# A change to a kernel

A Trainium2 kernel in raw Bass. Each change is traced through the code before it is run; then its result is given, and at the end why.

## The inputs

From the reference program:

~~~python
kernel_name = 'mk_vit_tower_d2_tok_img768_r4_e3bd7b'
~~~

The reference program's inputs, by name, type and shape:

~~~text
x: float32 [128, 3, 64, 64]
L0_tok_proj_weight: float32 [192, 3, 32, 32]
L0_tok_proj_bias: float32 [192]
L0_tok_pinv: float32 [256, 1024]
L0_attn_Wq: float32 [192, 192]
L0_attn_bq: float32 [192]
L0_attn_Wk: float32 [192, 192]
L0_attn_bk: float32 [192]
L0_attn_Wv: float32 [192, 192]
L0_attn_bv: float32 [192]
L0_attn_rel_table: float32 [255, 192]
L0_attn_Wpk: float32 [192, 192]
L0_attn_bpk: float32 [192]
L0_attn_Wpq: float32 [192, 192]
L0_attn_bpq: float32 [192]
L0_attn_Wo: float32 [192, 192]
L0_attn_bo: float32 [192]
L0_ffn_gate_weight: float32 [8, 192]
L0_ffn_gate_bias: float32 [8]
L0_ffn_w1: float32 [8, 128, 192]
L0_ffn_w2: float32 [8, 192, 128]
L0_ffn_w3: float32 [8, 128, 192]
L0_ffn_sw1: float32 [128, 192]
L0_ffn_sw2: float32 [192, 128]
L0_ffn_sw3: float32 [128, 192]
L1_attn_w_qkv: float32 [192, 576]
L1_attn_b_qkv: float32 [576]
L1_attn_w_proj: float32 [192, 192]
L1_attn_b_proj: float32 [192]
L1_ffn_Wr: float32 [192, 8]
L1_ffn_W1: float32 [8, 192, 768]
L1_ffn_b1: float32 [8, 768]
L1_ffn_W2: float32 [8, 768, 192]
L1_ffn_b2: float32 [8, 192]
~~~

## The kernel

This version passes the check below. Parts that the changes do not touch are left out, as marked.

~~~python
from contextlib import ExitStack
import concourse.bass as bass
from concourse import mybir
F32 = mybir.dt.float32
BF16 = mybir.dt.bfloat16
ALU = mybir.AluOpType
ACT = mybir.ActivationFunctionType
AX = mybir.AxisListType
RMAX = bass.bass_isa.ReduceOp.max
P = 128
IMAGES, CHANS, SIDE, PATCH, OLD = 128, 3, 64, 16, 32
S = (SIDE // PATCH) ** 2
T = IMAGES * S
NT = T // P
IPT = P // S
BLK = 512
NB = T // BLK
TPB = BLK // P
E = 192
EH = E // 2
H, D = 12, 16
HG = H // 2
# ... lines 23 to 29 left out
SLOT_TILES = (2 * T + NE1 * (P - 1)) // P
# ... lines 31 to 36 left out
def ds(start, size):
    return bass.ds(start, size)
def wait(eng, semaphore, count):
    if isinstance(count, int) and count <= 0:
        return
    eng.wait_ge(semaphore, count)
def wait_alone(eng, semaphore, count, passed):
    wait(eng, semaphore, count)
    if not isinstance(count, int):
        eng.sem_inc(passed, 1)
def in_slot(t, u):
    return 8 * (t - u) + 16
def steps(eng, n, stages):
# ... lines 50 to 63 left out
def tower(nc, a, out):
    ctx = ExitStack()
    with ctx:
        def sb(name, shape, dt=F32):
            return ctx.enter_context(nc.sbuf_tensor(name, shape, dt))
        early = ctx.enter_context(ExitStack())
        early_sems = []
        def sem(name):
            return ctx.enter_context(nc.semaphore(name))
        def early_sem(name):
            early_sems.append(early.enter_context(nc.semaphore(name)))
            return early_sems[-1]
        h = sb("h", [P, NT, E])
# ... lines 77 to 83 stand in the diff
        hmask16 = sb("hmask16", [EH, HG], BF16)
        lower4 = sb("lower4", [P, GROUPS * GROUPS])
        lower8 = sb("lower8", [P, 64])
        upper = sb("upper", [P, P])
# ... lines 88 to 93 stand in the diff
        place = sb("place", [P, 2, NT])
        place_i = sb("place_i", [P, 2, NT], mybir.dt.uint32)
        load_e = sb("load_e", [P, 4, NE1])
        of_tile = sb("of_tile", [P, SLOT_TILES])
        of_tile_i = sb("of_tile_i", [P, SLOT_TILES], mybir.dt.int32)
# ... lines 99 to 134 left out
        xn = sb("xn", [P, 2, E])
# ... lines 136 to 151 left out
        stats = sb("stats", [P, 8, NT])
# ... lines 153 to 158 left out
        def halves(buf, width=T):
            return buf[0:EH, :].rearrange("p (g t) -> p g t", g=2)
        xnT_v = halves(xnT)
        qT_v, kT_v, sT_v = halves(qT), halves(kT), halves(sT)
        pinv_v = big[:, 0:OC * 256].rearrange("p (o k) -> p o k", o=OC)
        pw_v = big[:, OC * 256:OC * 256 + OC * CHANS * E].rearrange("p (o k) -> p o k", o=OC)
# ... lines 165 to 170 stand in the diff
        wqkv32 = big[0:EH, 0:6 * E].rearrange("p (c n) -> p c n", c=2)
        wproj32 = big[0:EH, 6 * E:8 * E].rearrange("p (c n) -> p c n", c=2)
        wqkv16 = big[0:EH, 8 * E:11 * E].bitcast(BF16).rearrange("p (c n) -> p c n", c=2)
        wproj16 = big[0:EH, 11 * E:12 * E].bitcast(BF16).rearrange("p (c n) -> p c n", c=2)
        wround = big[0:EH, 12 * E:18 * E].rearrange("p (c n) -> p c n", c=2)
        w1_all = qks[0:EH + 1, :].rearrange("p (e c f) -> p e c f", e=NE1, c=2)
        w2_all = weights[:, 0:NE1 * FC * E].rearrange("p (e c n) -> p e c n", e=NE1, c=FC)
# ... lines 178 to 184 stand in the diff
        hidden0 = qT[:, 0:3 * 512].rearrange("p (u t) -> p u t", u=3)
        silu0 = qT[:, 3 * 512:6 * 512].rearrange("p (u t) -> p u t", u=3)
        pairs = big[:, 0:NT * 64]
        ties = big[:, NT * 64:2 * NT * 64]
        x16 = scores[:, :, :].bitcast(BF16)
# ... lines 190 to 197 stand in the diff
        passed = sem("passed")
        def moments_of(dve, t, u, steps_done, written, written_count):
            wait_alone(dve, written, written_count, passed)
            nc.vector.bn_stats(moments[:, u, :], h[:, ds(t, 1), :].rearrange("p a e -> p (a e)"))\
                .then_inc(steps_done, 1)
            wait_alone(dve, steps_done, 2 * t + 1, passed)
# ... lines 204 to 216 left out
        consts = early_sem("consts")
        x_loaded = [early_sem(f"x_loaded{u}") for u in range(2)]
        tokw = [early_sem(f"tokw{i}") for i in range(4)]
        wtok_ps = early_sem("wtok_ps")
        wtok_done = early_sem("wtok_done")
        pos_ps = early_sem("pos_ps")
        pos_sb = early_sem("pos_sb")
        pos_bd = early_sem("pos_bd")
        cleared = early_sem("cleared")
        LOADS = [(ident, "ident"), (hmask, "hmask"), (lower4, "lower4"), (lower8, "lower8"),
                 (wpk, "L0_attn_Wpk"), (wpq, "L0_attn_Wpq"), (relr, "rel_reversed"), (relf, "rel"),
# ... lines 228 to 233 stand in the diff
        xload = ctx.enter_context(nc.sbuf_tensor("xload", [P, 2, KC * P], F32))
        def load_x(sp, t, u):
            sp.dma_start(xload[:, u, :], a["x"][ds(t, 1), :, :].rearrange("a p k -> p (a k)")).then_inc(x_loaded[u], 16)
        def whole(buf):
            return buf[tuple(slice(None) for _ in buf.shape)]
        with nc.Block() as block:
            @block.sync
            def _(sp):
                pinv_d = a["L0_tok_pinv"]
                pw_d = a["L0_tok_proj_weight"]
                for i in range(4):
                    sp.dma_start(pinv_v[:, 2 * i:2 * i + 2, :], pinv_d[:, 2 * i:2 * i + 2, :]).then_inc(tokw[i], 16)
                    sp.dma_start(pw_v[:, 2 * i:2 * i + 2, :], pw_d[:, 2 * i:2 * i + 2, :]).then_inc(tokw[i], 16)
                for t in range(2):
                    load_x(sp, t, t)
            @block.gpsimd
            def _(pool):
                nc.gpsimd.memset(eps[:, :], EPS).then_inc(cleared, 1)
                nc.gpsimd.memset(ones16[:, :], 1.0).then_inc(cleared, 1)
                nc.gpsimd.memset(rounding[:, 0:1], ROUND).then_inc(cleared, 1)
                nc.gpsimd.memset(rounding[:, 1:2], -ROUND).then_inc(cleared, 1)
                nc.gpsimd.memset(comb[:, :, :], 1.0).then_inc(cleared, 1)
                nc.gpsimd.memset(stats[:, :, :], 0.0).then_inc(cleared, 1)
            @block.scalar
            def _(act):
                for buf, name in LOADS:
                    act.dma_start(whole(buf), a[name]).then_inc(consts, 16)
                for buf, name in ROWS:
                    act.dma_start(buf[:, :], a[name].partition_broadcast(P)).then_inc(consts, 16)
                act.wait_ge(consts, 16 * len(LOADS + ROWS))
                for n in range(4):
                    act.wait_ge(pos_ps, 4)
                    nc.scalar.activation(pos[:, n // 2, n % 2, :], bank[6][0:EH, 32 * n:32 * n + REL],
                                         ACT.Identity, bias=colb[:, 2 + n // 2, n % 2:n % 2 + 1]).then_inc(pos_sb, 1)
                nc.scalar.activation(ident16[:, :], ident[:, :], ACT.Copy).then_inc(pos_sb, 1)
                nc.scalar.activation(hmask16[:, :], hmask[:, :], ACT.Copy).then_inc(pos_sb, 1)
                nc.scalar.activation(upper16[:, :], upper[:, :], ACT.Copy).then_inc(pos_sb, 1)
# ... lines 271 to 289 left out
            def _(dve):
                for k in range(KC):
                    dve.wait_ge(wtok_ps, k + 1)
                    nc.vector.tensor_copy(wtok[:, k, :], bank[k][:, 0:E]).then_inc(wtok_done, 1)
                for n in range(4):
                    dve.wait_ge(pos_sb, n + 1)
                    dest = (pkbd, pqbd)[n // 2]
                    nc.vector.tensor_tensor(
# ... lines 298 to 304 stand in the diff
            "qk_ps", "v_ps", "qk_sb", "v_sb", "kbd_done", "s_ps", "s_sb"))
        v_stored = [sem(f"v_stored{u}") for u in range(2)]
        with nc.Block() as block:
            @block.sync
            def _(sp):
                def load(t, u):
                    wait(sp, embedded, t - 1)
                    load_x(sp, t, u)
                for t in range(2, 4):
                    load(t, t % 2)
                with sp.Fori(4, NT - 1, 2) as t:
                    for u in range(2):
                        load(t + u, u)
            @block.gpsimd
            def _(pool):
                def store(t, u):
                    pool.wait_ge(v_sb, t + 1)
                    pool.dma_start(by_key(v_scr, t), vt[:, u, :]).then_inc(v_stored[u], 16)
                steps(pool, NT, [(store, 0)])
                for u in range(2):
                    pool.wait_ge(v_stored[u], 8 * NT)
            @block.tensor
            def _(pe):
                def transpose(t, u):
                    pe.wait_ge(xn1, t + 1)
                    wait(pe, xt1, t)
                    for c in range(2):
                        mm = nc.tensor.transpose(bank[2][0:EH, c * P:(c + 1) * P], xn[:, u, c * EH:(c + 1) * EH],
                                                 ident[:, :])
                    mm.then_inc(tr1, 1)
                def embed(t, u):
                    pe.wait_ge(x_loaded[u], in_slot(t, u))
# ... lines 337 to 367 left out
            def _(act):
# ... lines 369 to 386 left out
                steps(act, NT, [(copy_s, 5), (copy_qk, 3), (copy_x, 2), (deviation, 0)])
            @block.vector
            def _(dve):
                def norm(t, u):
                    wait(dve, tr1, t - 1)
                    normalise(dve, t, u, sdev1, inv1, xn1, xn[:, u, :])
                def residual(t, u):
                    dve.wait_ge(embedded, t + 1)
                    nc.vector.tensor_tensor(h[:, ds(t, 1), :].rearrange("p a e -> p (a e)"), bank[u][:, 0:E],
                                            tokb[:, :], ALU.add).then_inc(h_done, 1)
                    moments_of(dve, t, u, ln1, h_done, t + 1)
                def values(t, u):
                    dve.wait_ge(v_ps, t + 1)
                    wait(dve, v_stored[u], in_slot(t, u) - 16)
                    nc.vector.tensor_tensor(vt[:, u, :], bank[4][:, 0:E], bv[:, :], ALU.add).then_inc(v_sb, 1)
                def keys(t, u):
                    wait(dve, s_ps, t - 1)
                    dve.wait_ge(qk_sb, 4 * t + 4)
                    for g in range(2):
                        nc.vector.tensor_tensor(
                            kbd[:, u, g, :].rearrange("p (b m j) -> p b m j", b=IPT, m=HG),
                            kT_v[:, g, ds(t * P, P)].rearrange("p (b j) -> p b j", b=IPT).unsqueeze(2)
                            .broadcast_to([EH, IPT, HG, S]),
                            hmask[:, :].unsqueeze(1).unsqueeze(3).broadcast_to([EH, IPT, HG, S]),
                            ALU.mult).then_inc(kbd_done, 1)
                steps(dve, NT, [(keys, 4), (values, 3), (norm, 1), (residual, 0)])
        ki_done, t2_ps, t2_sb, qs_done, d_ps, p_done, pt_ps, pt_sb, sm = (early_sem(n) for n in (
            "ki_done", "t2_ps", "t2_sb", "qs_done", "d_ps", "p_done", "pt_ps", "pt_sb", "sm"))
        ss_done, exp_done, share_done = early_sem("ss_done"), early_sem("exp_done"), early_sem("share_done")
        stage = kbd[:, :, :, :].rearrange("p u g k -> p (u g k)")[:, 0:16 * P]\
            .rearrange("p (u i k g b) -> p u i k g b", u=2, i=2, k=2, g=2)
        def at_position(buf, i):
            return buf.rearrange("p g (b i) -> p g b i", i=S)[:, :, :, ds(i, 1)].rearrange("p g b i -> p g (b i)")
# ... lines 420 to 433 stand in the diff
                steps(pool, S, [(keys, 0)])
                def queries(n, u):
                    if isinstance(n, int) and n < 2:
# ... lines 437 to 441 left out
                steps(pool, S // 2, [(queries, 0)])
            @block.tensor
            def _(pe):
                def key_terms(j, u):
                    pe.wait_ge(ki_done, j + 1)
                    wait_alone(pe, t2_sb, j - 1, passed)
# ... lines 448 to 451 left out
                steps(pe, S, [(key_terms, 0)])
                def query_terms(n, u):
                    pe.wait_ge(qs_done, 2 * n + 2)
                    pe.wait_ge(ss_done, 2 * n + 2)
                    wait_alone(pe, sm, 4 * n - 7, passed)
# ... lines 457 to 471 left out
                steps(pe, S // 2, [(query_terms, 1), (turn, 2)])
# ... lines 473 to 499 left out
            def _(dve):
# ... lines 501 to 505 left out
                def shift(n, u):
                    dve.wait_ge(d_ps, n + 1)
                    wait(dve, pt_ps, n - 1)
                    nc.vector.tensor_tensor(scores[:, u, :], bank[2 + u][:, 0:2 * E],
                                            t2[:, ds(2 * n, 2), :].rearrange("p i k -> p (i k)"),
                                            ALU.add).then_inc(sm, 1)
# ... lines 512 to 516 left out
                def share(n, u):
                    dve.wait_ge(exp_done, n + 1)
                    nc.vector.tensor_reduce(mass[:, u, :], by_head(scores[:, u, :]), AX.X, ALU.add).then_inc(sm, 1)
# ... lines 520 to 525 left out
        def tail_sems(tag):
            return {n: sem(n + tag) for n in (
                "moments", "sdev", "inverse", "xn", "turned", "xt", "gathered", "gate_ps", "gate_sb")}
        def tail_on_pe(pe, s, gate_w):
            def turn(t, u):
                pe.wait_ge(s["xn"], t + 1)
# ... lines 532 to 572 left out
        pv_ps, ot_sb, o_ps, h2 = (sem(n) for n in ("pv_ps", "ot_sb", "o_ps", "h2"))
        v_loaded = [sem(f"v_loaded{u}") for u in range(2)]
        vbd_done = [sem(f"vbd_done{g}") for g in range(2)]
        vrep = kT[0:EH, 0:2 * IPT * E].rearrange("p (u b e) -> p u b e", u=2, b=IPT)
        def spread_values(eng, t, u, g):
            eng.wait_ge(v_loaded[u], in_slot(t, u))
            wait(eng, pv_ps, t - 1)
            shape = [EH, IPT, HG, D]
# ... lines 581 to 584 left out
        with nc.Block() as block:
            @block.sync
            def _(sp):
                src = v_scr
                def load(t, u):
                    wait(sp, vbd_done[0], t - 1)
                    wait(sp, vbd_done[1], t - 1)
                    sp.dma_start(vrep[:, u, :, :],
                                 src[:, ds(t * IPT, IPT), :].unsqueeze(0).broadcast_to([HG, S, IPT, E]))\
                        .then_inc(v_loaded[u], 16)
                steps(sp, NT, [(load, 0)])
# ... lines 596 to 617 left out
            def _(act):
                def keep_o(t, u):
                    act.wait_ge(pv_ps, t + 1)
                    wait(act, o_ps, t - 1)
                    nc.scalar.activation(ot[:, u, :, :].rearrange("p g t -> p (g t)"), bank[u][0:EH, 0:2 * P],
                                         ACT.Copy).then_inc(ot_sb, 1)
                copy_x, deviation = tail_on_act(act, tail2)
                steps(act, NT, [(copy_x, 4), (keep_o, 1), (deviation, 2)])
            @block.gpsimd
            def _(pool):
                gather = tail_on_pool(pool, tail2)
                steps(pool, NT, [(gather, 4), (lambda t, u: spread_values(nc.gpsimd, t, u, 1), 0)])
            @block.vector
            def _(dve):
                def residual(t, u):
                    tile = h[:, ds(t, 1), :].rearrange("p a e -> p (a e)")
                    dve.wait_ge(o_ps, t + 1)
                    nc.vector.tensor_tensor(tile, bank[2 + u][:, 0:E], tile, ALU.add).then_inc(h2, 1)
                    dve.wait_ge(h2, 2 * t + 1)
                    nc.vector.tensor_tensor(tile, tile, bo[:, :], ALU.add).then_inc(h2, 1)
                    moments_of(dve, t, u, tail2["moments"], h2, 2 * t + 2)
                norm, keep_gate = tail_on_dve(dve, tail2)
                steps(dve, NT, [(keep_gate, 5), (norm, 3), (lambda t, u: spread_values(nc.vector, t, u, 0), 0),
                                (residual, 2)])
        r0, sig_done = sem("r0"), sem("sig_done")
        def ranks(link, value, n, lower, rank, eligible=None):
            shape = [P, NT, n, n]
# ... lines 645 to 657 left out
            def _(act):
                nc.scalar.activation(logits[:, :, :], logits[:, :, :], ACT.Sigmoid).then_inc(sig_done, 1)
# ... lines 660 to 688 left out
        h13_ps, silu_done, hid_done, y_ps, y_done = (sem(n) for n in (
            "h13_ps", "silu_done", "hid_done", "y_ps", "y_done"))
        EXP = NE0 + 1
        wq1_loaded, amw, prw, ln3 = (sem(n) for n in ("wq1_loaded", "amw", "prw", "ln3"))
# ... lines 693 to 703 left out
        with nc.Block() as block:
            @block.sync
            def _(sp):
                sp.dma_start(wqkv32, a["L1_attn_w_qkv"]).then_inc(wq1_loaded, 16)
                sp.dma_start(wproj32, a["L1_attn_w_proj"]).then_inc(wq1_loaded, 16)
            @block.gpsimd
            def _(pool):
                pool.wait_ge(amw, 3)
                nc.gpsimd.partition_all_reduce(peaks[:, WQ_:WP_ + 1], peak[:, WQ_:WP_ + 1], P, RMAX).then_inc(prw, 1)
# ... lines 713 to 741 left out
            def _(act):
                def one(blk):
                    for e in range(EXP):
                        n = blk * EXP + e
                        act.wait_ge(h13_ps, n + 1)
                        wait(act, hid_done, n - 2)
                        nc.scalar.activation(silu0[:, e % 3, :], bank[2 * (e % 3)][:, :], ACT.Silu)\
                            .then_inc(silu_done, 1)
                one(0)
                with act.Fori(1, NB, 1) as blk:
                    one(blk)
            @block.vector
            def _(dve):
# ... lines 755 to 760 left out
                def add(blk, e):
                    n = blk * EXP + e
                    for k in range(TPB):
# ... lines 764 to 766 left out
                        nc.vector.scalar_tensor_tensor(
                            tile, bank[6 + k // 2][:, (k % 2) * E:(k % 2 + 1) * E],
                            comb[:, ds(blk * TPB + k, 1), e:e + 1].rearrange("p a e -> p (a e)"), tile,
                            ALU.mult, ALU.add).then_inc(y_done, 1)
                def one(blk):
# ... lines 772 to 776 left out
                    for k in range(TPB):
                        t = blk * TPB + k
                        wait_alone(dve, y_done, 4 * (blk * EXP + EXP - 1) + k + 1, passed)
# ... lines 780 to 789 left out
        sdev3, inv3, xn3, am3, pr3, sc3 = (sem(n) for n in ("sdev3", "inv3", "xn3", "am3", "pr3", "sc3"))
        w1_loaded, w2_loaded = sem("w1_loaded"), sem("w2_loaded")
# ... lines 792 to 796 left out
        with nc.Block() as block:
            @block.scalar
            def _(act):
                load_w2(act, range(EARLY_W2))
                act.wait_ge(ln3, 2 * NT)
                nc.scalar.activation(sdevs[:, 0, :], meanvars[:, :, 1], ACT.Sqrt, bias=eps[:, 0:1]).then_inc(sdev3, 1)
            @block.vector
            def _(dve):
# ... lines 805 to 822 left out
                absmax(peak[:, X_:X_ + 1], xall.rearrange("p n e -> p (n e)")).then_inc(am3, 1)
# ... lines 824 to 827 left out
            def _(pool):
                for used in early_sems:
                    pool.sem_clear(used)
                pool.wait_ge(am3, 1)
                nc.gpsimd.partition_all_reduce(peaks[:, X_:X_ + 1], peak[:, X_:X_ + 1], P, RMAX).then_inc(pr3, 1)
        early.close()
        xr4, xi4, tr4, xt4, q_ps4, v_ps4, q_sb4, v_sb4, st4, pr4, am4, sc4 = (sem(n) for n in (
            "xr4", "xi4", "tr4", "xt4", "q_ps4", "v_ps4", "q_sb4", "v_sb4", "st4", "pr4", "am4", "sc4"))
        xt16 = xt[:, :, :, :].rearrange("p u c t -> p u (c t)").bitcast(BF16)
        with nc.Block() as block:
            @block.vector
            def _(dve):
                def quantise(t, u):
                    nc.vector.tensor_scalar(xn[:, u, :], xall[:, ds(t, 1), :].rearrange("p a e -> p (a e)"),
                                            qi[:, X_:X_ + 1], ROUND, ALU.mult, ALU.add).then_inc(xr4, 1)
# ... lines 843 to 846 left out
                def values(t, u):
                    tile = vall[:, ds(t, 1), :].rearrange("p a e -> p (a e)")
                    dve.wait_ge(v_ps4, t + 1)
                    nc.vector.scalar_tensor_tensor(tile, bank[4 + u][:, 0:E], prod[:, 0:1], bv1[:, :],
                                                   ALU.mult, ALU.add).then_inc(v_sb4, 1)
                    dve.wait_ge(v_sb4, t + 1)
                    absmax(stats[:, V_, ds(t, 1)], tile).then_inc(st4, 1)
                    dve.wait_ge(q_sb4, 4 * t + 4)
                    absmax(stats[0:EH, Q_, ds(t, 1)], qT_v[:, :, ds(t * P, P)]).then_inc(st4, 1)
                    absmax(stats[0:EH, K_, ds(t, 1)], kT_v[:, :, ds(t * P, P)]).then_inc(st4, 1)
                steps(dve, NT, [(quantise, 0), (values, 2)])
                dve.wait_ge(st4, 3 * NT)
                nc.vector.tensor_reduce(peak[:, Q_:V_ + 1], stats[:, Q_:V_ + 1, :], AX.X, ALU.max).then_inc(am4, 1)
# ... lines 860 to 863 left out
            def _(pool):
                pool.wait_ge(am4, 1)
                nc.gpsimd.partition_all_reduce(peaks[:, Q_:V_ + 1], peak[:, Q_:V_ + 1], P, RMAX).then_inc(pr4, 1)
# ... lines 867 to 905 left out
        qr5, q5, kr5, k5, v5, s_ps5, s_sb5, sc_ps5, sm5, exp5, p5, st5, am5, pr5, sc5 = (sem(n) for n in (
            "qr5", "q5", "kr5", "k5", "v5", "s_ps5", "s_sb5", "sc_ps5", "sm5", "exp5", "p5", "st5", "am5", "pr5",
            "sc5"))
        vr5 = sem("vr5")
        v_stored16 = [sem(f"v_stored16_{u}") for u in range(2)]
# ... lines 911 to 914 left out
        kbd5 = [sem(f"kbd5_{g}") for g in range(2)]
# ... lines 916 to 923 left out
        with nc.Block() as block:
            @block.gpsimd
            def _(pool):
                def store(t, u):
                    pool.wait_ge(v5, t + 1)
                    pool.dma_start(by_key(v_scr16, t), v16[:, u, :]).then_inc(v_stored16[u], 16)
                steps(pool, NT, [(lambda t, u: spread_keys(nc.gpsimd, t, u, 1), 1), (store, 1)])
                for u in range(2):
                    pool.wait_ge(v_stored16[u], 8 * NT)
                pool.wait_ge(am5, 1)
                nc.gpsimd.partition_all_reduce(peaks[:, P_:P_ + 1], peak[:, P_:P_ + 1], P, RMAX).then_inc(pr5, 1)
            @block.vector
            def _(dve):
# ... lines 937 to 957 left out
                def values(t, u):
                    nc.vector.tensor_scalar(xn[:, u, :], vall[:, ds(t, 1), :].rearrange("p a e -> p (a e)"),
                                            qi[:, V_:V_ + 1], ROUND, ALU.mult, ALU.add).then_inc(vr5, 1)
                    dve.wait_ge(vr5, t + 1)
                    wait(dve, v_stored16[u], in_slot(t, u) - 16)
# ... lines 963 to 1020 left out
        pr6, pi6, tr6, pt6, o_ps6, o_sb6, st6, am6, par6, sc6 = (sem(n) for n in (
            "pr6", "pi6", "tr6", "pt6", "o_ps6", "o_sb6", "st6", "am6", "par6", "sc6"))
        v16_loaded = [sem(f"v16_loaded{u}") for u in range(2)]
        vbd16_done = [sem(f"vbd16_done{g}") for g in range(2)]
        vrep16 = kT[0:EH, 0:IPT * E].bitcast(BF16).rearrange("p (u b e) -> p u b e", u=2, b=IPT)
        CELLS = IPT * EH
        def spread_values16(eng, t, u, g):
            eng.wait_ge(v16_loaded[u], in_slot(t, u))
# ... lines 1029 to 1034 left out
        with nc.Block() as block:
            @block.sync
            def _(sp):
                src = v_scr16
                def load(t, u):
                    wait(sp, vbd16_done[0], t - 1)
                    wait(sp, vbd16_done[1], t - 1)
                    sp.dma_start(vrep16[:, u, :, :],
                                 src[:, ds(t * IPT, IPT), :].unsqueeze(0).broadcast_to([HG, S, IPT, E]))\
                        .then_inc(v16_loaded[u], 16)
                steps(sp, NT, [(load, 0)])
            @block.vector
            def _(dve):
                def range_of(t, u):
                    dve.wait_ge(o_sb6, t + 1)
                    absmax(stats[0:EH, O_, ds(t, 1)], oT_v[:, :, ds(t * P, P)]).then_inc(st6, 1)
                steps(dve, NT, [(range_of, 4), (lambda t, u: spread_values16(nc.vector, t, u, 0), 0)])
                dve.wait_ge(st6, NT)
                nc.vector.tensor_reduce(peak[:, O_:O_ + 1], stats[:, O_, :], AX.X, ALU.max).then_inc(am6, 1)
                scales(dve, par6, sc6, O_, O_ + 1)
                nc.vector.tensor_scalar(prod[:, 3:4], qs[:, O_:O_ + 1], qs[:, WP_:WP_ + 1], None, ALU.mult)\
                    .then_inc(sc6, 1)
            @block.gpsimd
            def _(pool):
                steps(pool, NT, [(lambda t, u: spread_values16(nc.gpsimd, t, u, 1), 0)])
                pool.wait_ge(am6, 1)
                nc.gpsimd.partition_all_reduce(peaks[:, O_:O_ + 1], peak[:, O_:O_ + 1], P, RMAX).then_inc(par6, 1)
# ... lines 1062 to 1085 left out
            def _(act):
# ... lines 1087 to 1103 left out
                steps(act, NT, [(keep_o, 3), (keep_p, 1), (quantise, 0)])
        or7, oi7, w_ps7, h7 = (sem(n) for n in ("or7", "oi7", "w_ps7", "h7"))
        tail7 = tail_sems("7")
        with nc.Block() as block:
            @block.vector
            def _(dve):
                def residual(t, u):
                    tile = h[:, ds(t, 1), :].rearrange("p a e -> p (a e)")
                    dve.wait_ge(w_ps7, t + 1)
                    nc.vector.scalar_tensor_tensor(tile, bank[2 + u][:, 0:E], prod[:, 3:4], tile, ALU.mult, ALU.add)\
                        .then_inc(h7, 1)
                    dve.wait_ge(h7, 2 * t + 1)
                    nc.vector.tensor_tensor(tile, tile, bproj[:, :], ALU.add).then_inc(h7, 1)
                    moments_of(dve, t, u, tail7["moments"], h7, 2 * t + 2)
                norm, keep_gate = tail_on_dve(dve, tail7)
                steps(dve, NT, [(keep_gate, 6), (norm, 3), (residual, 1)])
            @block.tensor
            def _(pe):
                def project(t, u):
                    pe.wait_ge(oi7, t + 1)
                    wait(pe, h7, 2 * t - 2)
                    for g in range(2):
                        mm = nc.tensor.matmul(bank[2 + u][:, 0:E], x16[0:EH, u, g * P:(g + 1) * P], wproj16[:, g, :],
                                              start=(g == 0), stop=(g == 1))
                    mm.then_inc(w_ps7, 1)
                turn, gate = tail_on_pe(pe, tail7, gate1)
                steps(pe, NT, [(gate, 5), (turn, 4), (project, 1)])
            @block.scalar
            def _(act):
                load_w2(act, range(EARLY_W2, NE1))
                copy_x, deviation = tail_on_act(act, tail7)
                def quantise(t, u):
                    nc.scalar.activation(ot[:, u, :, :], oT_v[:, :, ds(t * P, P)], ACT.Identity,
                                         bias=rounding[0:EH, 0:1], scale=qi[0:EH, O_:O_ + 1]).then_inc(or7, 1)
                    act.wait_ge(or7, t + 1)
                    wait(act, w_ps7, t - 1)
                    nc.scalar.activation(x16[0:EH, u, 0:2 * P], ot[:, u, :, :].rearrange("p g t -> p (g t)"),
                                         ACT.Identity, bias=rounding[0:EH, 1:2]).then_inc(oi7, 1)
                steps(act, NT, [(copy_x, 4), (quantise, 0), (deviation, 2)])
            @block.gpsimd
# ... lines 1144 to 1150 stand in the diff
            def _(sp):
                for e in range(NE1):
# ... lines 1153 to 1160 stand in the diff
            @block.vector
            def _(dve):
                count = [0]
                def link(ins):
# ... lines 1165 to 1170 left out
                link(nc.vector.tensor_tensor(e[:, :, :], logits[:, :, :], small[:, :, 0:1].broadcast_to(shape8),
# ... lines 1172 to 1176 left out
                nc.vector.tensor_copy(small[:, 0, 0:1], small[:, 0, 0:1]).then_inc(chosen8, 1)
                link(nc.vector.scalar_tensor_tensor(e[:, :, :], rank[:, :, :], 2.0, e[:, :, :],
                                                    ALU.is_lt, ALU.mult))
                link(nc.vector.tensor_reduce(small[:, :, 0], e[:, :, :], AX.X, ALU.add))
                link(nc.vector.reciprocal(small[:, :, 1], small[:, :, 0]))
                link(nc.vector.tensor_tensor(comb[:, :, 0:NE1], e[:, :, :], small[:, :, 1:2].broadcast_to(shape8),
                                             ALU.mult))
                nc.vector.tensor_copy(small[:, 0, 0:1], small[:, 0, 0:1]).then_inc(comb8, 1)
                for k in range(2):
                    link(nc.vector.tensor_scalar(first[:, k, :, :], rank[:, :, :], float(k), None, ALU.is_equal))
                    link(nc.vector.tensor_tensor(chosen[:, :, :], first[:, k, :, :], comb[:, :, 0:NE1], ALU.mult))
                    link(nc.vector.tensor_reduce(weight[:, k, :], chosen[:, :, :], AX.X, ALU.add))
                count_e, tiles_e, before_e, end_e = (load_e[:, n, :] for n in range(4))
                dve.wait_ge(prefix8, 2)
                link(nc.vector.tensor_reduce(count_e, bank[5][:, 0:NT * NE1].rearrange("p (t e) -> p e t", t=NT),
                                             AX.X, ALU.add))
                link(nc.vector.tensor_scalar(tiles_e, count_e, P / 2 - 0.5, 1.0 / P, ALU.add, ALU.mult))
                link(nc.vector.tensor_scalar(tiles_e, tiles_e, ROUND, None, ALU.add))
                link(nc.vector.tensor_scalar(tiles_e, tiles_e, ROUND, None, ALU.subtract))
                square = pairs[:, 0:NE1 * NE1].rearrange("p (a b) -> p a b", a=NE1)
                link(nc.vector.tensor_tensor(square, lower8[:, :].rearrange("p (a b) -> p a b", a=NE1),
                                             tiles_e.unsqueeze(1).broadcast_to([P, NE1, NE1]), ALU.mult))
                link(nc.vector.tensor_reduce(before_e, square, AX.X, ALU.add))
                link(nc.vector.tensor_tensor(end_e, before_e, tiles_e, ALU.add))
                link(nc.vector.tensor_scalar(before_e, before_e, float(P), None, ALU.mult))
                link(nc.vector.tensor_tensor(rank[:, :, :], bank[4][:, 0:NT * NE1].rearrange("p (t e) -> p t e", t=NT),
                                             before_e.unsqueeze(1).broadcast_to(shape8), ALU.add))
# ... lines 1204 to 1206 left out
                nc.vector.tensor_copy(place_i[:, :, :], place[:, :, :]).then_inc(places, 1)
# ... lines 1208 to 1211 left out
                link(nc.vector.tensor_reduce(of_tile[:, :], over, AX.X, ALU.add))
                link(nc.vector.tensor_scalar(of_tile[:, :], of_tile[:, :], NE1 - 1.0, None, ALU.min))
                link(nc.vector.tensor_copy(of_tile_i[:, :], of_tile[:, :]))
                def add(t, u):
                    tile = h[:, ds(t, 1), :].rearrange("p a e -> p (a e)")
                    dve.wait_ge(b_ps8, t + 1)
                    nc.vector.tensor_tensor(tile, bank[2 + u][:, 0:E], tile, ALU.add).then_inc(b_sb8, 1)
                steps(dve, NT, [(add, 0)])
            @block.scalar
            def _(act):
# ... lines 1222 to 1224 left out
                def fetch(t, u):
                    wait(act, ct_ps8, t - 1)
                    nc.scalar.activation(combc[:, u, :], comb[:, ds(t, 1), 0:NE1].rearrange("p a e -> p (a e)"),
                                         ACT.Copy).then_inc(cc8, 1)
# ... lines 1229 to 1232 left out
                steps(act, NT, [(fetch, 0), (keep, 1)])
            @block.tensor
            def _(pe):
                pe.wait_ge(chosen8, 1)
# ... lines 1237 to 1239 left out
                nc.tensor.matmul(bank[4][:, 0:NT * NE1], upper16[:, :], chosen16[:, :], start=False, stop=True,
                                 skip_group_check=True).then_inc(prefix8, 1)
                nc.tensor.matmul(bank[5][:, 0:NT * NE1], ones16[:, :], chosen16[:, :], start=True, stop=True)\
                    .then_inc(prefix8, 1)
                def turn(t, u):
                    pe.wait_ge(cc8, t + 1)
# ... lines 1246 to 1249 left out
                    pe.wait_ge(ct_sb8, t + 1)
                    wait(pe, b_sb8, t - 1)
                    nc.tensor.matmul(bank[2 + u][:, 0:E], combT[:, u, :], b2r[:, :], start=True, stop=True)\
                        .then_inc(b_ps8, 1)
# ... lines 1254 to 1287 stand in the diff
                pe.wait_ge(w2_loaded, 16 * NE1)
                pe.wait_ge(ones_row, 2)
                def turn_x(t, u):
                    pe.wait_ge(xs_loaded[u], in_slot(t, u))
                    wait(pe, xt9, t - 1)
                    for c in range(2):
                        mm = nc.tensor.transpose(bank[4 + u][0:EH, c * P:(c + 1) * P],
                                                 xs[:, u, c * EH:(c + 1) * EH], ident[:, :])
                    mm.then_inc(tr9, 1)
                def up(t, u):
                    expert = pe.value_load(of_tile_i[0:1, ds(t, 1)], min_val=0, max_val=NE1 - 1)
                    wait_alone(pe, xt9, t + 1, passed)
                    for half in range(2):
                        wait(pe, (ra9, rd9)[half], t)
                        for c in range(2):
                            rows = EH + c
                            mm = nc.tensor.matmul(
                                bank[half][:, 0:FH], xsT[0:rows, u, c, :],
                                w1_all[0:rows, ds(expert, 1), c, half * FH:(half + 1) * FH]
# ... lines 1307 to 1317 left out
                def down(t, u):
                    expert = pe.value_load(of_tile_i[0:1, ds(t, 1)], min_val=0, max_val=NE1 - 1)
                    wait_alone(pe, ta9, t + 1, passed)
                    wait_alone(pe, td9, t + 1, passed)
                    wait_alone(pe, yc9, t - 1, passed)
# ... lines 1323 to 1327 left out
                steps(pe, SLOT_TILES, [(down, 4), (turn_h, 3), (up, 2), (turn_x, 1)])
            @block.scalar
            def _(act):
# ... lines 1331 to 1343 left out
                steps(act, SLOT_TILES, [(keep, 3), (relu, 2), (copy_x, 1)])
            @block.vector
            def _(dve):
# ... lines 1347 to 1355 left out
                def output(t, u):
                    dve.wait_ge(y9, t + 1)
                    wait(dve, y_stored[u], in_slot(t, u) - 16)
                    nc.vector.tensor_copy(y_out[:, u, :], bank[6 + u][:, 0:E]).then_inc(yc9, 1)
                steps(dve, SLOT_TILES, [(output, 4), (keep, 3), (relu, 2)])
# ... lines 1361 to 1378 stand in the diff
                    nc.vector.scalar_tensor_tensor(h[:, t, :], y_in[:, 1, t, :], weight[:, 1, t:t + 1], h[:, t, :],
                                                   ALU.mult, ALU.add).then_inc(out10, 1)
            @block.sync
            def _(sp):
                out_v = out.rearrange("(n p) e -> p n e", p=P)
                for b in range(NB):
                    sp.wait_ge(out10, TPB * (b + 1))
                    sp.dma_start(out_v[:, b * TPB:(b + 1) * TPB, :], h[:, b * TPB:(b + 1) * TPB, :])\
                        .then_inc(stored, 16)
                sp.wait_ge(stored, 16 * NB)
def kernel(**inputs):
    import numpy as np
# ... lines 1391 to 1393 left out
    i = {k: np.asarray(v) for k, v in inputs.items()}
    def rows(w):
        return w.reshape(2, EH, -1).transpose(1, 0, 2)
    def column(b):
        return b.reshape(-1, EH).T
    x = i["x"].reshape(IMAGES, CHANS, 4, PATCH, 4, PATCH).transpose(1, 3, 5, 0, 2, 4)
    x = x.reshape(KC, P, NT, P).transpose(2, 1, 0, 3).reshape(NT, P, KC * P)
    near = i["L0_attn_rel_table"][P - 1 - (S - 1):P - 1 + S]
    up = np.stack([np.concatenate([i["L0_ffn_" + w], i["L0_ffn_s" + w][None]]) for w in ("w1", "w3")])
    down = np.concatenate([i["L0_ffn_w2"], i["L0_ffn_sw2"][None]])
    p = np.arange(P)
    arrays = {
        "x": x,
        "L0_tok_pinv": i["L0_tok_pinv"].T.reshape(OC, P, PATCH * PATCH).transpose(1, 0, 2),
        "L0_tok_proj_weight": i["L0_tok_proj_weight"].reshape(E, CHANS, OC, P).transpose(3, 2, 1, 0)
        .reshape(P, OC, CHANS * E),
        "rel": rows(near.T), "rel_reversed": rows(near[::-1].T),
        "L0_attn_columns": np.stack([column(i["L0_attn_b" + n]) for n in ("q", "k", "pk", "pq")], 1),
        "L1_attn_columns": np.stack([column(i["L1_attn_b_qkv"][n * E:(n + 1) * E]) for n in range(2)], 1),
        "L1_attn_b_v": i["L1_attn_b_qkv"][2 * E:],
        "L0_ffn_gate_weight": rows(i["L0_ffn_gate_weight"].T), "L1_ffn_Wr": rows(i["L1_ffn_Wr"]),
        "L0_ffn_w13": up.reshape(2, NE0 + 1, INTER, 2, EH).transpose(4, 0, 1, 3, 2),
        "L0_ffn_w2": down.transpose(2, 0, 1),
        "L1_attn_w_qkv": rows(i["L1_attn_w_qkv"]), "L1_attn_w_proj": rows(i["L1_attn_w_proj"]),
        "L1_ffn_W1": i["L1_ffn_W1"].reshape(NE1, 2, EH, FF).transpose(0, 2, 1, 3).reshape(NE1, EH, 2 * FF),
        "L1_ffn_W2": i["L1_ffn_W2"].reshape(NE1, FC, P, E).transpose(0, 2, 1, 3).reshape(NE1, P, FC * E),
# ... lines 1420 to 1425 stand in the diff
        "lower8": np.broadcast_to(np.tril(np.ones((NE0, NE0), np.float32), -1).reshape(1, -1), (P, NE0 ** 2)),
    }
    for n in ("Wq", "Wk", "Wv", "Wo", "Wpk", "Wpq"):
        arrays["L0_attn_" + n] = rows(i["L0_attn_" + n])
    for n in ("L0_tok_proj_bias", "L0_attn_bv", "L0_attn_bo", "L1_attn_b_proj", "L0_ffn_gate_bias"):
        arrays[n] = i[n]
    arrays = {k: np.ascontiguousarray(v) for k, v in arrays.items()}
    nc = bacc.Bacc("TRN2", target_bir_lowering=False, num_devices=1)
    aps = {k: nc.dram_tensor("in_" + k, v.shape, mb.dt.from_np(v.dtype), kind="ExternalInput").ap()
           for k, v in arrays.items()}
    out = nc.dram_tensor("out", (T, E), mb.dt.float32, kind="ExternalOutput").ap()
    tower(nc, aps, out)
    r = run_bass_kernel_spmd(nc, [{"in_" + k: v for k, v in arrays.items()}], core_ids=[0])
    return r.results[0]["out"].reshape(IMAGES, S, E)
~~~

## The check

Each version is built for the chip and then run in the instruction-level simulator with its race detector on. The run must end, and the outputs must be finite and agree with the reference within bounds. A version can fail by a data race, a semaphore race, a deadlock, NaN or inf, wrong values, a read of memory that it has not written, or a refusal by the build. The simulator fills memory that was never written with NaN and refuses most reads of bytes that still belong to an earlier tile. The race detector takes semaphore waits and drains, with what follows from them, as order. Queue order serves between TensorE's matmuls and transposes, except in the row-tile case below; on another engine it does not order a compute instruction's write after an earlier compute instruction's read, whatever the distance. It also counts as data races, when nothing orders them, two engines on one PSUM bank and 32-partition quadrant, reads included; two matmuls from different row tiles of one tiling mode into one bank and quadrant; and two Pool instructions in which different Q7 cores both read or both write the same 16 partitions, the cores being counted from each operand's start partition. A wait on an engine's compute instruction covers its earlier compute instructions. Most reads of SBUF or PSUM bytes last written under another tensor's name are refused, padding included.

## Change 1, to the kernel above

~~~diff
--- before.py
+++ after.py
@@ -77,7 +77,7 @@
         xnT = sb("xnT", [P, 2 * T])
         qks = sb("qks", [P, 3 * 2 * T])
         qT, kT, sT = (qks[:, n * 2 * T:(n + 1) * 2 * T] for n in range(3))
-        big = sb("big", [P, 2 * T + S * E])
+        big = sb("big", [P, 2 * T + NT * (E + 1)])
         ident = sb("ident", [P, P])
         ident16 = sb("ident16", [P, P], BF16)
         hmask = sb("hmask", [EH, HG])
@@ -88,6 +88,9 @@
         upper16 = sb("upper16", [P, P], BF16)
         ones16 = sb("ones16", [P, P], BF16)
         slot_no = sb("slot_no", [P, SLOT_TILES])
+        token_no = sb("token_no", [P, NT])
+        rows_of = sb("rows_of", [P, SLOT_TILES])
+        row_i = sb("row_i", [P, 2], mybir.dt.uint32)
         chosen16 = sb("chosen16", [P, NT * NE1], BF16)
         first = sb("first", [P, 2, NT, NE1])
         weight = sb("weight", [P, 2, NT])
@@ -165,6 +168,7 @@
         pT_v = big[0:EH, 0:2 * T].rearrange("p (g t) -> p g t", g=2)
         t2 = big[:, 2 * T:2 * T + S * E].rearrange("p (i k) -> p i k", i=S)
         xall = t2
+        rows_x = big[:, 2 * T:2 * T + NT * (E + 1)].rearrange("p (n c) -> p n c", n=NT)
         vall = sT[:, 0:NT * E].rearrange("p (n e) -> p n e", n=NT)
         q16 = xnT[0:EH, 0:2 * P].bitcast(BF16).rearrange("p (u g t) -> p u g t", u=2, g=2)
         k16 = xnT[0:EH, 2 * P:4 * P].bitcast(BF16).rearrange("p (u g t) -> p u g t", u=2, g=2)
@@ -178,7 +182,7 @@
         hidden = big[:, 0:2 * FF].rearrange("p (u f) -> p u f", u=2)
         hiddenT = big[:, 2 * FF:4 * FF].rearrange("p (u f) -> p u f", u=2)
         y_out = big[:, 4 * FF:4 * FF + 2 * E].rearrange("p (u e) -> p u e", u=2)
-        xs = xn
+        xs = sb("xs", [P, 2, E + 1])
         xsT = big[0:EH + 1, 4 * FF + 2 * E:4 * FF + 2 * E + 4 * P].rearrange("p (u c t) -> p u c t", u=2, c=2)
         y_in = qks[:, 0:2 * NT * E].rearrange("p (k n e) -> p k n e", k=2, n=NT)
         oT_v = xnT_v
@@ -190,8 +194,8 @@
         vbd16 = vbd[:, :, :, :, :].rearrange("p u g b k -> p u (g b k)").bitcast(BF16)
         kbd16 = kbd[:, :, :, :].rearrange("p u g k -> p u (g k)").bitcast(BF16)
         v_scr = nc.dram_tensor("v_scratch", [S, IMAGES, E], F32, kind="Internal").ap()
-        x_slots = nc.dram_tensor("x_slots", [SLOT_TILES * P, E], F32, kind="Internal").ap()
-        y_slots = nc.dram_tensor("y_slots", [SLOT_TILES * P, E], F32, kind="Internal").ap()
+        x_slots = nc.dram_tensor("x_slots", [SLOT_TILES * P, E + 1], F32, kind="Internal").ap()
+        y_rows = nc.dram_tensor("y_rows", [2 * T + SLOT_TILES * P, E], F32, kind="Internal").ap()
         v_scr16 = nc.dram_tensor("v_scratch16", [S, IMAGES, E], BF16, kind="Internal").ap()
         def by_key(scratch, t):
             return scratch[:, ds(t * IPT, IPT), :].rearrange("j b e -> b j e")
@@ -228,6 +232,7 @@
                  (colb, "L0_attn_columns"), (wq, "L0_attn_Wq"), (wk, "L0_attn_Wk"), (wv, "L0_attn_Wv"),
                  (wo, "L0_attn_Wo"), (gate0, "L0_ffn_gate_weight"), (gate1, "L1_ffn_Wr"),
                  (bqk1, "L1_attn_columns"), (w13, "L0_ffn_w13"), (w2, "L0_ffn_w2"), (upper, "upper"), (slot_no, "slot_numbers"),
+                 (token_no, "token_numbers"),
                  (b2r, "L1_ffn_b2")]
         ROWS = [(tokb, "L0_tok_proj_bias"), (bv, "L0_attn_bv"), (bo, "L0_attn_bo"),
                 (bproj, "L1_attn_b_proj"), (bv1, "L1_attn_b_v"), (gbias, "L0_ffn_gate_bias")]
@@ -298,7 +303,7 @@
                         dest[:, n % 2, :, :],
                         pos[:, n // 2, n % 2, :].unsqueeze(1).broadcast_to([EH, HG, REL]),
                         hmask[:, :].unsqueeze(2).broadcast_to([EH, HG, REL]), ALU.mult).then_inc(pos_bd, 1)
-        slots_zero = early_sem("slots_zero")
+        slots_zero, zeros_ready = early_sem("slots_zero"), early_sem("zeros_ready")
         embedded, h_done, ln1, sdev1, inv1, xn1, tr1, xt1 = (early_sem(n) for n in (
             "embedded", "h_done", "ln1", "sdev1", "inv1", "xn1", "tr1", "xt1"))
         qk_ps, v_ps, qk_sb, v_sb, kbd_done, s_ps, s_sb = (early_sem(n) for n in (
@@ -420,14 +425,15 @@
         with nc.Block() as block:
             @block.sync
             def _(sp):
-                zeros = stats[:, :, :].rearrange("p a n -> p (a n)")
-                width = zeros.shape[1]
-                sp.dma_start(x_slots.rearrange("(p n) e -> p (n e)", p=P).rearrange("p (r c) -> p r c", c=width),
-                             zeros.unsqueeze(1).broadcast_to([P, SLOT_TILES * E // width, width]))\
+                sp.wait_ge(zeros_ready, 1)
+                sp.dma_start(x_slots[:, 0:E].rearrange("(n p) e -> p n e", p=P),
+                             xn[:, 0:1, :].broadcast_to([P, SLOT_TILES, E])).then_inc(slots_zero, 16)
+                sp.dma_start(x_slots[:, E:E + 1], a["idle_rows"], allow_slow_non_contiguous=True)\
                     .then_inc(slots_zero, 16)
-                sp.wait_ge(slots_zero, 16)
+                sp.wait_ge(slots_zero, 32)
             @block.gpsimd
             def _(pool):
+                nc.gpsimd.memset(xn[:, 0, :], 0.0).then_inc(zeros_ready, 1)
                 def keys(j, u):
                     wait(pool, t2_ps, j - 1)
                     nc.gpsimd.tensor_copy(stage[:, u, 0, 0, :, :], at_position(kT_v, j)).then_inc(ki_done, 1)
@@ -1144,7 +1150,7 @@
             def _(pool):
                 def keep_rows(t, u):
                     pool.wait_ge(tail7["xn"], t + 1)
-                    nc.gpsimd.tensor_copy(xall[:, ds(t, 1), :].rearrange("p a e -> p (a e)"), xn[:, u, :])\
+                    nc.gpsimd.tensor_copy(rows_x[:, ds(t, 1), 0:E].rearrange("p a e -> p (a e)"), xn[:, u, :])\
                         .then_inc(tail7["gathered"], 1)
                 steps(pool, NT, [(keep_rows, 0)])
             @block.sync
@@ -1153,8 +1159,8 @@
                     sp.dma_start(w1_all[0:EH, e, :, :].rearrange("p c f -> p (c f)"), a["L1_ffn_W1"][e, :, :])\
                         .then_inc(w1_loaded, 16)
                 sp.dma_start(w1_all[EH:EH + 1, :, 1, :], a["L1_ffn_b1"]).then_inc(w1_loaded, 16)
-        cc8, chosen8, prefix8, places, scattered = (sem(n) for n in (
-            "cc8", "chosen8", "prefix8", "places", "scattered"))
+        cc8, chosen8, prefix8, places, scattered, numbered = (sem(n) for n in (
+            "cc8", "chosen8", "prefix8", "places", "scattered", "numbered"))
         r8, exp8, comb8, ct_ps8, ct_sb8, b_ps8, b_sb8 = (sem(n) for n in (
             "r8", "exp8", "comb8", "ct_ps8", "ct_sb8", "b_ps8", "b_sb8"))
         with nc.Block() as block:
@@ -1254,34 +1260,52 @@
                 steps(pe, NT, [(turn, 0), (bias, 1)])
             @block.gpsimd
             def _(pool):
+                nc.gpsimd.tensor_copy(rows_x[:, :, E], token_no[:, :]).then_inc(numbered, 1)
                 pool.wait_ge(places, 1)
-                for t in range(NT):
-                    for k in range(2):
+                for k in range(2):
+                    pool.wait_ge(numbered, k + 1)
+                    for t in range(NT):
                         pool.indirect_dma_start(
                             out=x_slots, out_offset=bass.IndirectOffsetOnAxis(ap=place_i[:, k, t:t + 1], axis=0),
-                            in_=xall[:, t, :], in_offset=None).then_inc(scattered, 16)
-                pool.wait_ge(scattered, 16 * 2 * NT)
+                            in_=rows_x[:, t, :], in_offset=None).then_inc(scattered, 16)
+                    pool.wait_ge(scattered, 16 * NT * (k + 1))
+                    if k == 0:
+                        nc.gpsimd.tensor_scalar(rows_x[:, :, E], token_no[:, :], float(T), None, ALU.add)\
+                            .then_inc(numbered, 1)
         xs_loaded = [sem(f"xs_loaded{u}") for u in range(2)]
         y_stored = [sem(f"y_stored{u}") for u in range(2)]
         ones_row, tr9, xt9, up9, ra9, rd9, turn9, ta9, td9, y9, yc9 = (sem(n) for n in (
             "ones_row", "tr9", "xt9", "up9", "ra9", "rd9", "turn9", "ta9", "td9", "y9", "yc9"))
+        numbers_kept, row_ready = sem("numbers_kept"), sem("row_ready")
         FH = FF // 2
         with nc.Block() as block:
             @block.sync
             def _(sp):
                 def load(t, u):
                     wait(sp, tr9, t - 1)
+                    wait(sp, numbers_kept, t - 1)
                     sp.dma_start(xs[:, u, :], x_slots[ds(t * P, P), :]).then_inc(xs_loaded[u], 16)
-                def store(t, u):
-                    sp.wait_ge(yc9, t + 1)
-                    sp.dma_start(y_slots[ds(t * P, P), :], y_out[:, u, :]).then_inc(y_stored[u], 16)
-                steps(sp, SLOT_TILES, [(store, 5), (load, 0)])
-                for u in range(2):
-                    sp.wait_ge(y_stored[u], 8 * SLOT_TILES)
+                steps(sp, SLOT_TILES, [(load, 0)])
             @block.gpsimd
             def _(pool):
                 for u in range(2):
                     nc.gpsimd.memset(xsT[EH:EH + 1, u, :, :], 1.0).then_inc(ones_row, 1)
+                pool.wait_ge(ones_row, 2)
+                def keep_numbers(t, u):
+                    pool.wait_ge(xs_loaded[u], in_slot(t, u))
+                    nc.gpsimd.tensor_copy(rows_of[:, ds(t, 1)], xs[:, u, E:E + 1]).then_inc(numbers_kept, 1)
+                def send(t, u):
+                    pool.wait_ge(numbers_kept, t + 1)
+                    wait(pool, y_stored[u], in_slot(t, u) - 16)
+                    nc.gpsimd.tensor_copy(row_i[:, u:u + 1], rows_of[:, ds(t, 1)]).then_inc(row_ready, 1)
+                    wait_alone(pool, row_ready, t + 1, passed)
+                    wait_alone(pool, yc9, t + 1, passed)
+                    pool.indirect_dma_start(
+                        out=y_rows, out_offset=bass.IndirectOffsetOnAxis(ap=row_i[:, u:u + 1], axis=0),
+                        in_=y_out[:, u, :], in_offset=None).then_inc(y_stored[u], 16)
+                steps(pool, SLOT_TILES, [(send, 5), (keep_numbers, 1)])
+                for u in range(2):
+                    pool.wait_ge(y_stored[u], 8 * SLOT_TILES)
             @block.tensor
             def _(pe):
                 pe.wait_ge(w1_loaded, 16 * (NE1 + 1))
@@ -1361,18 +1385,17 @@
         fetched = [sem(f"fetched{b}") for b in range(NB)]
         sum10, out10, stored = sem("sum10"), sem("out10"), sem("stored")
         with nc.Block() as block:
-            @block.gpsimd
-            def _(pool):
-                for t in range(NT):
+            @block.scalar
+            def _(act):
+                for b in range(NB):
                     for k in range(2):
-                        pool.indirect_dma_start(
-                            out=y_in[:, k, t, :], out_offset=None, in_=y_slots,
-                            in_offset=bass.IndirectOffsetOnAxis(ap=place_i[:, k, t:t + 1], axis=0))\
-                            .then_inc(fetched[t // TPB], 16)
+                        rows = y_rows[k * T + b * BLK:k * T + (b + 1) * BLK, :]
+                        act.dma_start(y_in[:, k, b * TPB:(b + 1) * TPB, :], rows.rearrange("(n p) e -> p n e", p=P))\
+                            .then_inc(fetched[b], 16)
             @block.vector
             def _(dve):
                 for t in range(NT):
-                    dve.wait_ge(fetched[t // TPB], 16 * 2 * TPB)
+                    dve.wait_ge(fetched[t // TPB], 32)
                     nc.vector.scalar_tensor_tensor(h[:, t, :], y_in[:, 0, t, :], weight[:, 0, t:t + 1], h[:, t, :],
                                                    ALU.mult, ALU.add).then_inc(sum10, 1)
                     dve.wait_ge(sum10, t + 1)
@@ -1420,6 +1443,8 @@
         "L1_ffn_b1": i["L1_ffn_b1"][None], "L1_ffn_b2": i["L1_ffn_b2"],
         "upper": np.triu(np.ones((P, P), np.float32), 1),
         "slot_numbers": np.broadcast_to(np.arange(SLOT_TILES, dtype=np.float32), (P, SLOT_TILES)),
+        "token_numbers": np.arange(T, dtype=np.float32).reshape(NT, P).T,
+        "idle_rows": np.arange(2 * T, 2 * T + SLOT_TILES * P, dtype=np.float32)[:, None],
         "ident": np.eye(P, dtype=np.float32),
         "hmask": np.equal(np.arange(EH)[:, None] // D, np.arange(HG)[None]).astype(np.float32),
         "lower4": np.broadcast_to(np.tril(np.ones((GROUPS, GROUPS), np.float32), -1).reshape(1, -1), (P, GROUPS ** 2)),
~~~

### Trace

1. The hunks, in order.
- `big` widens from `2*T + S*E` to `2*T + NT*(E+1)` columns.
- New tensors `token_no` [128,16], `rows_of` [128,SLOT_TILES], `row_i` [128,2] uint32.
- New view `rows_x` [128,16,193] of `big` from column 4096.
- `xs` becomes its own tensor [128,2,193].
- `x_slots` gains column E; `y_slots` becomes `y_rows` with 2T + SLOT_TILES·P rows.
- `token_no` joins `LOADS`.
- New early semaphore `zeros_ready`.
- Zeroing of `x_slots` now reads `xn[:, 0, :]`, set by a Pool memset; a second DMA fills column E; `slots_zero` waits for 32.
- `keep_rows` writes `rows_x` instead of `xall`.
- New semaphore `numbered`.
- The scatter runs k-outer, with a number column written before each pass.
- Expert block: new `numbers_kept`, `row_ready`; the store moves to Pool as an indirect scatter into `y_rows`.
- The final fetch becomes plain DMAs from ACT; the wait on `fetched` is 32.
- Host arrays `token_numbers`, `idle_rows`.

2. Constants and space. S = 16, T = 2048, NT = 16, NB = 4, TPB = 4. `lower8` is [P,64] and is viewed with `a=NE1` as NE1×NE1, so NE1 = 8. SLOT_TILES = (4096 + 1016)//128 = 39. `big` goes from 7168 to 7184 columns, 64 bytes more. The other growth per partition is 64 + 156 + 8 + 1544 bytes, about 1.8 KiB in all. Most allocations are left out, so no total can be formed. Four semaphores are added.

3. `consts`. The wait is `16 * len(LOADS + ROWS)`, so it grows with the new entry. `token_no` is first read many blocks later. Shapes agree: `reshape(NT, P).T` is [128,16], and entry [p,n] is n·128+p, the output's `(n p)` order.

4. Zeroing. Is `xn[:, 0, :]` read before it is zero? SP waits `zeros_ready >= 1`, raised by the memset itself. Is it overwritten during the read? SP ends on `slots_zero >= 32`, the full count of both DMAs, and the printed lines of this block hold no other write of `xn`. The two DMAs write columns 0..191 and column 192, which are disjoint bytes. The source keeps partitions in dim 0 and repeats in a later dim, which a source may do. The column DMA has 4992 rows, 4992 = 16·312, so each engine gets about 312 descriptors, far under 65,535. `zeros_ready` is an early semaphore, cleared later with the others.

5. `rows_x` spans columns 4096..7183, exactly the end of `big`. `keep_rows` writes columns 0..191 of each of 16 rows. `xall` at the same bytes is last read, in the printed lines, by `quantise` blocks earlier. The bf16 weight views end at column 12E = 2304 and `ties` at 2048, below 4096. Column E is written by the copy that raises `numbered` to 1. Its last element, column 7183, is among the 16 new columns and is written before the k = 0 scatter, which waits `numbered >= 1`. All 193 columns are therefore written under `big`.

6. Scatter. For k = 0, 16 DMAs bring `scattered` to 256. Pool waits for `16 * NT * 1` = 256, the full count, before `tensor_scalar` rewrites column E with token + 2048. That wait orders the rewrite after the DMA reads. For k = 1, `numbered >= 2` orders the scatter after the rewrite, and the final wait is 512. Unfilled slots keep zeros and the idle number 4096 + row, at most 9087, inside the 9088 rows of `y_rows`. All row numbers are distinct and exact in fp32. The two Pool writes of column E are separated by waits and use all 128 partitions from partition 0.

7. Loads of `xs`. `in_slot(t,u)` = 8(t−u)+16: 16 for t = 0 and 1, 32 for t = 2, 320 for t = 38. Load t waits `tr9 >= t-1` and `numbers_kept >= t-1`. For t = 2 these cover `turn_x(0)` and `keep_numbers(0)`, the two readers of slot 0. For t = 38 they need 37, so tiles 0..36, the last earlier user of slot 0. One load per slot is in flight, so each `xs_loaded[u]` count is unambiguous. `turn_x` reads columns 0..191 only.

8. `send`. `numbers_kept >= t+1` orders the read of `rows_of[:, t]` after its write on the same engine. `y_stored[u] >= in_slot - 16` is 0 for t = 0 and 1, 16 for t = 2, 304 for t = 38 (19 earlier even tiles). It orders the write of `row_i[:, u]` after the DMA t−2 that read it. `row_ready >= t+1` and `yc9 >= t+1` precede the scatter. DVE `output` waits the same `y_stored` count before it rewrites `y_out[:, u]`. The copy is fp32 to uint32 between SBUF tensors, legal memory for GpSimd.

9. Deadlock? The body of `steps` is left out; taking the number as a lag, at step s Pool runs `send(s-5)` then `keep_numbers(s-1)`. `send(s-5)` needs `output(s-5)`, run at DVE step s−1. That needs `down(s-5)` at PE step s−1, after `turn_x(s-3)` at PE step s−2. That needs load s−3, which needs `numbers_kept >= s-4`, tiles up to s−5, done at Pool step s−4. `output(s-5)` also needs `send(s-7)`, two Pool steps earlier. No cycle forms.

10. `passed`. PE raises it in `wait_alone` in this block, and Pool now does too. No printed line waits on it, so the added increments meet no wait.

11. The tail wait of the expert block is `pool.wait_ge(y_stored[u], 8 * SLOT_TILES)` = 312. With 39 tiles, even tiles number 20 and give 320 on `y_stored[0]`; odd tiles number 19 and give 304 on `y_stored[1]`. A wait for 312 on slot 1 could never pass. The passing code holds the same constant on SP with the same store counts, so it would have hung with 39. The value from step 2 must be wrong for the use here: lines 31 to 36, after the definition, are left out, and the passing run requires an even count. With 40 tiles both slots reach 320 = 8·40, and the new code issues one 16-increment per tile exactly as the removed store did. Corrected for 40: the last tile is 39 on slot 1, `in_slot` = 320, `y_rows` has 9216 rows, the largest idle number is 9215, and 5120 = 16·320. Steps 4 to 9 hold with these numbers.

12. Final fetch. Each `fetched[b]` gets two DMAs, and DVE waits 32, the full count. Rows 0..4095 of `y_rows` are each written once, since every token has one place for k = 0 and one for k = 1. Row k·2048 + n·128 + p lands in `y_in[p, k, n]`, matching `weight[:, k, t]`. The removed SP waits on `y_stored` reappear on Pool before the block ends, so the scatters land before ACT reads.

13. Weighing. No fault follows from the printed lines. The riskiest new access is the rewrite of `row_i[:, u]` while a scatter may read it, closed by `wait(pool, y_stored[u], in_slot(t, u) - 16)`. Next is the rewrite of column E, closed by the wait for 256 on `scattered`. Remaining risk lies in SBUF space, the strided column DMA and the left-out `steps`. The version should pass.

Verdict before the run: it passes the check (chance of passing: 66 in 100).

### Result

The version passed the check.

## Why change 1 passed

A near version failed with a data race:

~~~text
RaceCondition: Serialization hazard (Pool instruction with Q7 core 0 writing SBUF partitions 96-111 then Pool instruction with Q7 core 6 writing SBUF partitions 96-111): the earlier instruction is Pool instruction #203 and engine Pool is only synchronized with Pool instructions through #201 when the current instruction issues; two Q7 cores both reading, or both writing, the same 16 SBUF partitions at the same time can corrupt data and hang the Pool engine (seen on trn2 hardware). Make the Pool engine wait for the earlier instruction's completion before it issues the current one.
Earlier instruction:
[cut]
~~~

From that version to this one:

~~~diff
--- before.py
+++ after.py
@@ -1291,4 +1291,5 @@
                 for u in range(2):
                     nc.gpsimd.memset(xsT[EH:EH + 1, u, :, :], 1.0).then_inc(ones_row, 1)
+                pool.wait_ge(ones_row, 2)
                 def keep_numbers(t, u):
                     pool.wait_ge(xs_loaded[u], in_slot(t, u))
@@ -1298,6 +1299,6 @@
                     wait(pool, y_stored[u], in_slot(t, u) - 16)
                     nc.gpsimd.tensor_copy(row_i[:, u:u + 1], rows_of[:, ds(t, 1)]).then_inc(row_ready, 1)
-                    pool.wait_ge(row_ready, t + 1)
-                    pool.wait_ge(yc9, t + 1)
+                    wait_alone(pool, row_ready, t + 1, passed)
+                    wait_alone(pool, yc9, t + 1, passed)
                     pool.indirect_dma_start(
                         out=y_rows, out_offset=bass.IndirectOffsetOnAxis(ap=row_i[:, u:u + 1], axis=0),
~~~

The weakest place is the start of the Pool stream in the expert block. The rule comes from the message: two Q7 cores must not both write the same 16 partitions unless a wait or an explicit drain orders them.

`nc.gpsimd.memset(xsT[EH:EH + 1, u, :, :], 1.0)` starts at partition EH = 96. Cores are counted from the operand's start partition, so core 0 holds partitions 96-111. The new copy into `rows_of[:, ds(t, 1)]` starts at partition 0, so core 6 writes 6·16 = 96 to 111. This matches the cores in the message. The message names no lines; #203 is likely the second memset, and the later instruction is likely the first `keep_numbers` copy.

That copy's own wait, on `xs_loaded[u]`, follows a DMA and not the memsets. The Trainium skill, GPSIMD Engine Reference, states that consecutive Pool instructions are no barrier between cores. `pool.wait_ge(ones_row, 2)` closes the gap: each memset adds 1, so 2 means both have completed. The near version lacked this line and raced. The other two lines that differ, `wait_alone` on `row_ready` and on `yc9`, wait for the same counts as before and at most add an increment of `passed`; they put no wait after the memsets.

The memsets also stand in the kernel before the change. There no Pool compute instruction followed them in that block, so no second core wrote those partitions. The hazard is real on trn2; a chip run of either version is not run.

The trace in hindsight. The pass was forecast without its deciding line: no step mentions `pool.wait_ge(ones_row, 2)` or the memsets at partition 96. Step 13 named the `row_i` rewrite as riskiest. Steps 6 to 8, which closed several of the new accesses, carried the forecast.

Step 2's SLOT_TILES = 39 is false for the version that ran, and so are the figures built on it: 156 bytes in step 2, 4992 rows and 312 descriptors in step 4, 9087 and 9088 in step 6. 

Step 2's formula gives 39, which step 11 withdrew. An even count is forced, since 304 never reaches 312, but 40 is a guess about left-out lines. Step 9 rested on the unprinted body of `steps`, step 4 on the printed part of its block, and step 2 inferred NE1 = 8. The pass settles the doubts on SBUF space, the column DMA's build and deadlock in the simulator.

To carry over. When a change adds Pool compute instructions next to existing ones, compare the start partitions of their operands. Where they differ, as with a memset at partition 96 before a copy from partition 0, look for a wait on the earlier instruction's completion, even when the tensors are unrelated.
